# Stage 4 attention: suppression of absent edges in score group 1 moved from the tensor engine to ScalarE and GpSimd, with a new staging buffer

A Trainium2 kernel in raw Bass, reviewed for correctness before it was run.

## The reference

~~~python
import numpy as np
import jax
import jax.numpy as jnp
def _softmax(x, axis=-1):
    return jax.nn.softmax(x, axis=axis)
def _gelu(x):
    return jax.nn.gelu(x, approximate=True)
def _silu(x):
    return jax.nn.silu(x)
def _sigmoid(x):
    return jax.nn.sigmoid(x)
def _layernorm(x, axis=-1, eps=1e-05):
    m = jnp.mean(x, axis=axis, keepdims=True)
    v = jnp.var(x, axis=axis, keepdims=True)
    return (x - m) / jnp.sqrt(v + eps)
def _scatter_add(tgt, idx, src, axis=0):
    return tgt.at[idx].add(src)
def _segment_sum(src, seg, n):
    return jax.ops.segment_sum(src, seg, n)
kernel_name = 'mk_gnn_preln_d2_gnn_r32_5f2463'
def setup_inputs(seed: int=0):
    np.random.seed(seed)
    _w = jnp.asarray
    def _rec_inputs():
        import jax
        import jax.numpy as jnp
        _gk = jax.random.key(seed)
        x = -0.0003713 + 1 * jax.random.normal(jax.random.fold_in(_gk, 1), (3125, 128), jnp.float32)
        _s = jax.random.randint(jax.random.fold_in(_gk, 2), (50000,), 0, 3125, jnp.int32)
        _d = jax.random.randint(jax.random.fold_in(_gk, 3), (50000,), 0, 3125, jnp.int32)
        _loop = jnp.arange(3125, dtype=jnp.int32)
        src = jnp.concatenate([_s, _d, _loop])
        dst = jnp.concatenate([_d, _s, _loop])
        _o = jnp.argsort(dst, stable=True)
        src = src[_o]
        dst = dst[_o]
        edge_weight = jax.random.uniform(jax.random.fold_in(_gk, 12), (103125,), jnp.float32, 0.0, 0.999999)
        return (x, src, dst, edge_weight)
    x, src, dst, edge_weight = _rec_inputs()
    def _L0_gnn_setup():
        import jax, jax.numpy as jnp
        import numpy as np
        N_NODES = 3125
        TAU = 1.0
        key = jax.random.key(seed)
        ks = jax.random.split(key, 7)
        in_c, out_c = (128, 128)
        E = 50000
        x = jax.random.normal(ks[0], (N_NODES, in_c), dtype=jnp.float32)
        edge_index = jax.random.randint(ks[1], (2, E), 0, N_NODES, dtype=jnp.int64)
        time_diffs = jax.random.uniform(ks[2], (E,), dtype=jnp.float32)
        sc = 1.0 / np.sqrt(in_c)
        W_S_w = jax.random.uniform(ks[3], (out_c, in_c), jnp.float32, -sc, sc)
        W_S_b = jax.random.uniform(ks[4], (out_c,), jnp.float32, -sc, sc)
        W_N_w = jax.random.uniform(ks[5], (out_c, in_c), jnp.float32, -sc, sc)
        W_N_b = jax.random.uniform(ks[6], (out_c,), jnp.float32, -sc, sc)
        return {'x': x, 'edge_index': edge_index, 'time_diffs': time_diffs, 'W_S_w': W_S_w, 'W_S_b': W_S_b, 'W_N_w': W_N_w, 'W_N_b': W_N_b}
    _L0_gnn_all = _L0_gnn_setup()
    _L0_gnn_in = {k: v for k, v in _L0_gnn_all.items() if k in ('W_S_w', 'W_S_b', 'W_N_w', 'W_N_b')}
    del _L0_gnn_all
    def _L1_gnn_setup():
        import jax, jax.numpy as jnp
        import numpy as np
        N, E, D_IN, D_OUT = (3125, 25000, 128, 128)
        key = jax.random.key(seed)
        ks = jax.random.split(key, 11)
        s = 1.0 / np.sqrt(D_IN)
        return {'x': jax.random.normal(ks[0], (N, D_IN), jnp.float32), 'edge_index': jax.random.randint(ks[1], (2, E), 0, N, jnp.int64), 'Wq': jax.random.normal(ks[2], (D_IN, D_OUT), jnp.float32) * s, 'bq': jax.random.normal(ks[3], (D_OUT,), jnp.float32) * 0.01, 'Wk': jax.random.normal(ks[4], (D_IN, D_OUT), jnp.float32) * s, 'bk': jax.random.normal(ks[5], (D_OUT,), jnp.float32) * 0.01, 'Wv': jax.random.normal(ks[6], (D_IN, D_OUT), jnp.float32) * s, 'bv': jax.random.normal(ks[7], (D_OUT,), jnp.float32) * 0.01, 'Ws': jax.random.normal(ks[8], (D_IN, D_OUT), jnp.float32) * s, 'bs': jax.random.normal(ks[9], (D_OUT,), jnp.float32) * 0.01}
    _L1_gnn_all = _L1_gnn_setup()
    _L1_gnn_in = {k: v for k, v in _L1_gnn_all.items() if k in ('Wq', 'bq', 'Wk', 'bk', 'Wv', 'bv', 'Ws', 'bs')}
    del _L1_gnn_all
    return {'x': x, 'src': src, 'dst': dst, 'edge_weight': edge_weight, 'L0_gnn_W_S_w': _L0_gnn_in['W_S_w'], 'L0_gnn_W_S_b': _L0_gnn_in['W_S_b'], 'L0_gnn_W_N_w': _L0_gnn_in['W_N_w'], 'L0_gnn_W_N_b': _L0_gnn_in['W_N_b'], 'L1_gnn_Wq': _L1_gnn_in['Wq'], 'L1_gnn_bq': _L1_gnn_in['bq'], 'L1_gnn_Wk': _L1_gnn_in['Wk'], 'L1_gnn_bk': _L1_gnn_in['bk'], 'L1_gnn_Wv': _L1_gnn_in['Wv'], 'L1_gnn_bv': _L1_gnn_in['bv'], 'L1_gnn_Ws': _L1_gnn_in['Ws'], 'L1_gnn_bs': _L1_gnn_in['bs']}
def reference(x, src, dst, edge_weight, L0_gnn_W_S_w, L0_gnn_W_S_b, L0_gnn_W_N_w, L0_gnn_W_N_b, L1_gnn_Wq, L1_gnn_bq, L1_gnn_Wk, L1_gnn_bk, L1_gnn_Wv, L1_gnn_bv, L1_gnn_Ws, L1_gnn_bs):
    import jax
    import jax.numpy as jnp
    def _L0_gnn_ref(x, edge_index, time_diffs, W_S_w, W_S_b, W_N_w, W_N_b):
        import jax, jax.numpy as jnp
        import numpy as np
        N_NODES = 3125
        TAU = 1.0
        row, col = (edge_index[0], edge_index[1])
        self_features = x @ W_S_w.T + W_S_b
        neighbor_features = x[col] @ W_N_w.T + W_N_b
        time_weights = jnp.exp(-time_diffs / TAU)[:, None]
        weighted = neighbor_features * time_weights
        aggregated = jax.ops.segment_sum(weighted, row, num_segments=N_NODES)
        return jax.nn.relu(self_features + aggregated)
    def _L1_gnn_ref(x, edge_index, Wq, bq, Wk, bk, Wv, bv, Ws, bs):
        import jax, jax.numpy as jnp
        import numpy as np
        N, E, D_IN, D_OUT = (3125, 25000, 128, 128)
        src, dst = (edge_index[0], edge_index[1])
        n = x.shape[0]
        d = Wq.shape[1]
        q = x @ Wq + bq
        k = x @ Wk + bk
        v = x @ Wv + bv
        scale = 1.0 / d ** 0.5
        logits = jnp.sum(q[dst] * k[src], axis=-1) * scale
        m = jax.ops.segment_max(logits, dst, num_segments=n)
        ex = jnp.exp(logits - m[dst])
        denom = jax.ops.segment_sum(ex, dst, num_segments=n)
        alpha = ex / denom[dst]
        agg = jax.ops.segment_sum(alpha[:, None] * v[src], dst, num_segments=n)
        out = agg + x @ Ws + bs
        return jax.nn.elu(out)
    edge_index = jnp.stack([src, dst])
    h = jnp.maximum(_layernorm(x, axis=-1), 0.0)
    x = x + _L0_gnn_ref(h, edge_index, edge_weight, L0_gnn_W_S_w, L0_gnn_W_S_b, L0_gnn_W_N_w, L0_gnn_W_N_b)
    h = jnp.maximum(_layernorm(x, axis=-1), 0.0)
    x = x + _L1_gnn_ref(h, edge_index, L1_gnn_Wq, L1_gnn_bq, L1_gnn_Wk, L1_gnn_bk, L1_gnn_Wv, L1_gnn_bv, L1_gnn_Ws, L1_gnn_bs)
    return x
_drawn_inputs = setup_inputs
def setup_inputs(seed=0):
    import zlib
    import numpy as np
    out = dict(_drawn_inputs(seed))
    spreads = {}
    factors = {'L0_gnn_W_S_b': 6.314,
     'L1_gnn_Wq': 8.0,
     'L1_gnn_bq': 200.0,
     'L1_gnn_Wk': 8.0,
     'L1_gnn_bk': 200.0,
     'L1_gnn_bv': 23.578,
     'L1_gnn_bs': 22.398}
    for name, (base, spread) in spreads.items():
        noise = np.random.default_rng([zlib.crc32(name.encode()), seed]).standard_normal(out[name].shape)
        drawn = base * np.exp(spread * noise) if base else spread * noise
        out[name] = jnp.asarray(drawn.astype(out[name].dtype))
    for name, factor in factors.items():
        out[name] = (out[name] * factor).astype(out[name].dtype)
    return out
~~~

## The kernel before

This version passed the check below.

Parts that the change does not touch are left out, as marked.

~~~python
import math
from contextlib import ExitStack
import numpy as np
import concourse.bass as bass
from concourse import mybir
ALU = mybir.AluOpType
ACT = mybir.ActivationFunctionType
AX = mybir.AxisListType.X
F32 = mybir.dt.float32
BF16 = mybir.dt.bfloat16
I32 = mybir.dt.int32
P = 128
N = 3125
D = 128
E = 103125
NT = -(-N // P)
NP = NT * P
EPS = 1e-5
CHUNK = 256
NCH = -(-E // CHUNK)
EP = NCH * CHUNK
EC = EP // P
PAD_NODE = 1 << 20
TAIL = P
SLOTS = P
WIN = SLOTS + 1
REC = 8
R_LO, R_HI, R_W = 2, 3, 4
QN = 32
NQ = NP // (2 * QN)
NB = -(-NQ // 4)
NW = NB
WG = [(0, 2), (2, 3), (5, 3), (8, 3), (11, 2)]
EARLY = 1
KEYS = 2 * NT
GP = 8
PW = 1024 // GP
TWO = 2
BLOCKS = 4
HOTS = BLOCKS + 1
NG = QN // GP
FIELDS = 5
F_KEY, F_LO, F_W = 0, 1, 2
assert sum(n for _, n in WG) == NW
assert EC * P == EP and NQ % 2 == 0 and 2 * KEYS <= PW
TINY = 2.0 ** -60
EULER = math.e
STEEP = 2.0 ** 60
FLOOR = 2.0 ** 60
PC = [(a, min(4, NT - a)) for a in range(0, NT, 4)]
NPC = len(PC)
SLOTS0 = 2 * NG
assert NPC < SLOTS0 and NPC % 2 == 1 and NT % 2 == 1
HC = 5
NC = NT // HC
CW = HC * P
assert NC * HC == NT
SG = [(0, 7), (7, 6), (13, 6), (19, 6)]
NSG = len(SG)
LIFT = 1
LIFTED = SG[LIFT][0] * P
RING = 4
LOOP_FROM, LOOPS = 3, (NT - 4) // RING
LOOP_TO = LOOP_FROM + LOOPS * RING
STEPS = NT + 3
assert sum(n for _, n in SG) == NT and NSG % 2 == 0 and LOOP_TO < NT
TG = [(a, min(4, NT - a)) for a in range(0, NT, 4)]
FD = 640
NF = NP // FD
FH = FD // 2
def build_gnn(nc, x, dst, dst_next, dst_rows, samples, src, edge_weight, ids, consts, slow_iota,
              ws_t, wn_t, wq, wk, wv, wskip, b_s, b_n, bq, bk, bv, b_skip, out):
    outer = ExitStack()
    with outer:
        def sem(name):
            return outer.enter_context(nc.semaphore(name))
        def sb(stack, name, shape, dt=F32):
            return stack.enter_context(nc.sbuf_tensor(name, shape, dt))
        records = nc.dram_tensor("records", (EP + TAIL, REC), BF16).ap()
        gt = nc.dram_tensor("gt", (NT, P, NT, P), F32).ap()
        wt = nc.dram_tensor("wt", (NT, P, NT, P), F32).ap()
        bank = [outer.enter_context(nc.psum_tensor(f"bank{i}", [P, 2, 512], F32)) for i in range(4)]
        def ps(i):
            return bank[i // 2][:, i % 2, :]
        xs = sb(outer, "xs", [P, NT, D])
        hT = sb(outer, "hT", [P, NP])
        hv = sb(outer, "hv", [P, NT, D])
        kT = sb(outer, "kT", [P, NP])
        qT = sb(outer, "qT", [P, NP])
        wts = sb(outer, "wts", [P, 6, D])
        bcol = sb(outer, "bcol", [P, 4])
        brow = sb(outer, "brow", [P, 3, D])
        ident = sb(outer, "ident", [P, P])
        ident_b = sb(outer, "ident_b", [P, P], BF16)
        ones = sb(outer, "ones", [P, P])
        mean = sb(outer, "mean", [P, NT])
# ... lines 97 to 101 left out
        WS_, WN_, WQ_, WK_, WV_, WX_ = range(6)
# ... lines 103 to 142 left out
        xt = sb(win_stack, "xt", [P, FIELDS, NB * P], BF16)
        lo_tab = sb(win_stack, "lo_tab", [P, P, TWO], BF16)
        key_tab = sb(win_stack, "key_tab", [P, KEYS, TWO], BF16)
        ctab = sb(s1, "ctab", [P, 2 * P + KEYS])
        nid = sb(s1, "nid", [P, NW])
        samp_f = sb(s1, "samp_f", [P, NCH])
        nmean = sb(s1, "nmean", [P, NT])
        cnt = sb(s1, "cnt", [P, NW])
        first = sb(s1, "first", [P, NW])
        first_i = sb(s1, "first_i", [P, NW], I32)
        cnt2 = sb(s1, "cnt2", [P, NW])
        start_f = sb(s1, "start_f", [P, NW])
        start_i = sb(s1, "start_i", [P, NW], I32)
        bad = sb(s1, "bad", [P, 2])
        badsum = sb(s1, "badsum", [P, 1])
        dst_i = sb(s1, "dst_i", [P, EC], I32)
        dstn_i = sb(s1, "dstn_i", [P, EC], I32)
        src_i = sb(s1, "src_i", [P, EC], I32)
        w_in = sb(s1, "w_in", [P, EC])
        src_lo = sb(s1, "src_lo", [P, EC], I32)
        src_hi = sb(s1, "src_hi", [P, EC], I32)
        t_f = sb(s1, "t_f", [P, EC])
        rec = sb(s1, "rec", [P, EC, REC], BF16)
        rec32 = rec[:].bitcast(F32)
        rpad = sb(s1, "rpad", [P, REC // 2])
        chunk = sb(s1, "chunk", [P, NW, CHUNK])
        win = sb(s1, "win", [P, NW, WIN * REC], BF16)
        win4 = win[:].rearrange("p k (e f) -> p k e f", f=REC)
        win32 = win[:].bitcast(F32).rearrange("p k (e f) -> p k e f", f=REC // 2)
        ahead = sb(s1, "ahead", [P, NW, SLOTS])
        over = sb(s1, "over", [P, NW])
        xin = sb(s1, "xin", [P, NB, FIELDS, SLOTS], BF16)
        junk = xin[:].rearrange("p a b c -> p (a b c)")[:, 0:6 * NCH].rearrange("p (k c) -> p k c", k=6)
        s1.close()
        s2 = ExitStack()
        oh_lo = sb(s2, "oh_lo", [P, 2, QN // TWO, P, TWO], BF16)
        oh_key = sb(s2, "oh_key", [P, 2, QN // TWO, BLOCKS * KEYS, TWO], BF16)
        gst = sb(s2, "gst", [P, 2, NT, P])
        wst = sb(s2, "wst", [P, 2, P * NT])
        wsb = sb(s2, "wsb", [P, 2, 4 * P])
        hvb = sb(s2, "hvb", [P, 2, D])
        past_gl = sb(s2, "past_gl", [P, (P + KEYS) * (QN - TWO)], BF16)
        xn = sb(s2, "xn", [P, 2, HC, D])
        hc = sb(s2, "hc", [P, CW])
        stats = sb(s2, "stats", [P, HC, 6])
        mv = sb(s2, "mv", [P, HC, 2])
        ln_c = sb(s2, "ln_c", [P, 2, 2, HC])
        s2.close()
        s2f = ExitStack()
        f_dst = sb(s2f, "f_dst", [P, EC])
        f_src = sb(s2f, "f_src", [P, EC])
        f_w = sb(s2f, "f_w", [P, EC])
        f_i = sb(s2f, "f_i", [P, 2, EC], I32)
        f_dnum = sb(s2f, "f_dnum", [P, FD])
        f_snum = sb(s2f, "f_snum", [P, P])
        f_oh = sb(s2f, "f_oh", [P, P])
        f_od = sb(s2f, "f_od", [P, 2, FD])
        f_g = sb(s2f, "f_g", [P, 2, FD])
        s2f.close()
        win_stack.close()
        onehot = sem("onehot")
        groups = sem("groups")
        evacs = sem("evacs")
        st = [sem("st0"), sem("st1")]
        fs_load, fs_exp, fs_cvt, fs_num, fs_oh, fs_used, fs_mm, fs_ev, fs_st, fs_free = (
            sem(n) for n in ("fs_load", "fs_exp", "fs_cvt", "fs_num", "fs_oh", "fs_used", "fs_mm", "fs_ev", "fs_st", "fs_free"))
        s34 = ExitStack()
        vals = sb(s34, "vals", [P, NT, D + 1])
        turned, l0_ev, l0_mm, l0_add, hvb_ready, acc_mm, acc_ev = (
            sem(n) for n in ("turned", "l0_ev", "l0_mm", "l0_add", "hvb_ready", "acc_mm", "acc_ev"))
        fs_wl = [sem("fs_wl0"), sem("fs_wl1")]
        r_turned, ln_step, xn_scaled, xn_ready, ln_std, ln_inv, ln_done, xn_turned, hc_ready = (
            sem(n) for n in ("r_turned", "ln_step", "xn_scaled", "xn_ready", "ln_std", "ln_inv", "ln_done", "xn_turned", "hc_ready"))
        k_mm, q_mm, v_mm, skip_mm, proj_a, proj_v, s_qb = (
            sem(n) for n in ("k_mm", "q_mm", "v_mm", "skip_mm", "proj_a", "proj_v", "s_qb"))
        s4 = ExitStack()
        mx = sb(s4, "mx", [P, P])
        mcol = sb(s4, "mcol", [P, 1])
        diag = sb(s4, "diag", [P, P])
        mbc = sb(s4, "mbc", [P, 2, P])
        rden = sb(s4, "rden", [P, 2, 1])
        pre = sb(s4, "pre", [P, 2, D])
        pos = sb(s4, "pos", [P, 2, D])
        neg = sb(s4, "neg", [P, 2, D])
        res = sb(s4, "res", [P, 2, D])
        sm = sb(s4, "sm", [P, RING, NT * P])
        gl_sb = sb(s4, "gl_sb", [P, RING, NT * P])
        s4.close()
        s34.close()
        absent = hv[:].bitcast(BF16).rearrange("p t f -> p (t f)").rearrange("p (k c) -> p k c", k=2)
        gl = [sem(f"gl{k}") for k in range(RING)]
        absent_ready, lifted = sem("absent_ready"), sem("lifted")
        s_ready, masked, mx_ready, mt_ready, m_ready, dg_ready, mb_ready, mbc_ready = (
            sem(n) for n in ("s_ready", "masked", "mx_ready", "mt_ready", "m_ready", "dg_ready", "mb_ready", "mbc_ready"))
        sub_done, exp_done, num_ready, rd_ready, pre_ready = (
            sem(n) for n in ("sub_done", "exp_done", "num_ready", "rd_ready", "pre_ready"))
        pos_ready, pos_step, elu_exp, out_ready = (sem(n) for n in ("pos_ready", "pos_step", "elu_exp", "out_ready"))
        out_st = [sem("out_st0"), sem("out_st1")]
        block = outer.enter_context(nc.Block())
        def score_bank(g):
            return bank[g % 2][:].rearrange("p a b -> p (a b)")
        def live(t):
            return not isinstance(t, int) or 0 <= t < NT
        def xin_field(f):
            return xin[:, :, f, :]
        def win_field(cell):
            return win4[:, :, 0:SLOTS, cell]
        def pair(i):
            return bank[i][:].rearrange("p a b -> p (a b)")
        @block.sync
        def _(sp):
            sp.dma_start(ctab[:], consts).then_inc(s_const, 16)
            sp.dma_start(nid[:], ids).then_inc(s_const, 16)
            sp.dma_start(dst_i[:], dst.rearrange("(p c) -> p c", p=P)).then_inc(s_dst, 16)
            sp.dma_start(dstn_i[:], dst_next.rearrange("(p c) -> p c", p=P)).then_inc(s_dst, 16)
            sp.dma_start(src_i[:], src.rearrange("(p c) -> p c", p=P)).then_inc(s_src, 16)
            sp.dma_start(w_in[:], edge_weight.rearrange("(p c) -> p c", p=P)).then_inc(s_w, 16)
            sp.wait_ge(s_x0, 1)
            full = (NT - 1) * P
            sp.dma_start(xs[:, 0:NT - 1, :], x[0:full, :].rearrange("(t p) f -> p t f", p=P)).then_inc(s_x, 16)
            sp.dma_start(xs[0:N - full, NT - 1, :], x[full:N, :]).then_inc(s_x, 16)
            for i, w in enumerate((ws_t, wn_t, wq, wk, wv, wskip)):
                sp.dma_start(wts[:, i, :], w).then_inc(s_wts, 16)
            for i, b in enumerate((b_s, bq, bk)):
                sp.dma_start(bcol[:, i:i + 1], b.rearrange("(p a) -> p a", a=1)).then_inc(s_wts, 16)
            for i, b in enumerate((b_n, bv, b_skip)):
                sp.dma_start(brow[:, i, :], b.rearrange("(a f) -> a f", a=1).to_broadcast([P, D])).then_inc(s_wts, 16)
            sp.wait_ge(s_rec, 3)
# ... lines 271 to 282 left out
            def load_w(t, v):
                tile = sp.snap(t) if not isinstance(t, int) else t
                sp.wait_ge(turned, NPC * t + 1)
                sp.dma_start(wst[:, v, :],
# ... lines 287 to 319 left out
            def load_g(t, v):
                tile = t if isinstance(t, int) else sp.snap(t)
                if not isinstance(t, int) or t >= RING:
                    sp.wait_ge(masked, 2 + (t - RING + 1) * NSG)
                sp.dma_start(gl_sb[:, v, :], gt[bass.ds(tile, 1), :, :, :].rearrange("b p h n -> (b p) (h n)")).then_inc(gl[v], 16)
            for t in range(RING):
                load_g(t, t)
            end_stage(sp, 3)
            def store_rows(t, u):
                sp.wait_ge(out_ready, 2 + t + 1)
                if isinstance(t, int):
                    rows = min(P, N - t * P)
                    sp.dma_start(out[t * P:t * P + rows, :], res[0:rows, u, :]).then_inc(out_st[u], 16)
# ... lines 333 to 344 left out
        def _(pool):
# ... lines 346 to 356 left out
                    pool.indirect_dma_start(chunk[:, k, :], None, dst_rows,
                                            bass.IndirectOffsetOnAxis(first_i[:, k:k + 1], 0)).then_inc(s_chunk[g], 16)
            pool.wait_ge(s_recst, 32)
            for g, (a, n) in enumerate(WG):
                pool.wait_ge(s_start, g + 1)
                for k in range(a, a + n):
                    pool.indirect_dma_start(win[:, k, :], None, records,
                                            bass.IndirectOffsetOnAxis(start_i[:, k:k + 1], 0)).then_inc(s_win[g], 16)
            pool.wait_ge(s_flag, 1)
            slow = pool.value_load(flag[0:1, 0:1], min_val=0, max_val=1)
            end_stage(pool, 1)
            end_stage(pool, 2)
            pool.memset(vals[:, :, D:D + 1], 1.0)
            for d in range(NC):
                pool.wait_ge(ln_done, d + 1)
                if d >= 2:
                    pool.wait_ge(xn_turned, d - 1)
                inv, shift = (ln_c[:, d % 2, r, :].unsqueeze(2).to_broadcast([P, HC, D]) for r in range(2))
                pool.tensor_tensor(xn[:, d % 2, :, :], xs[:, d * HC:(d + 1) * HC, :], inv, ALU.mult).then_inc(xn_scaled, 1)
                pool.wait_ge(xn_scaled, d + 1)
                pool.tensor_tensor(xn[:, d % 2, :, :], xn[:, d % 2, :, :], shift, ALU.add).then_inc(xn_ready, 1)
            end_stage(pool, 3)
            def subtract_max(t, v):
                pool.wait_ge(mbc_ready, 1 + t + 1)
                for a, n in SG:
                    part = sm[:, v, a * P:(a + n) * P].rearrange("p (h d) -> p h d", d=P)
                    pool.tensor_tensor(part, part, mbc[:, v % 2:v % 2 + 1, :].to_broadcast([P, n, P]),
                                       ALU.subtract).then_inc(sub_done, 1)
            def elu_rows(t, u, uses):
                pool.wait_ge(pos_ready, t + 1)
                pool.wait_ge(out_st[u], 16 * uses + 16)
                pool.tensor_tensor(res[:, u, :], pos[:, u, :],
                                   xs[:, bass.ds(t, 1), :].rearrange("p t f -> p (t f)"), ALU.add).then_inc(pos_step, 1)
                pool.wait_ge(pos_step, t + 1)
                pool.wait_ge(elu_exp, 3 * t + 3)
                pool.tensor_tensor(res[:, u, :], res[:, u, :], neg[:, u, :], ALU.add).then_inc(out_ready, 1)
            def pool_step(t, v, uses):
                if live(t - 1):
                    subtract_max(t - 1, (v - 1) % RING)
                if live(t - 3):
                    elu_rows(t - 3, (v - 3) % 2, uses)
            for t in range(LOOP_FROM):
                pool_step(t, t % RING, 0)
            with pool.Fori(0, LOOPS) as i:
                for k in range(RING):
                    pool_step(i * RING + LOOP_FROM + k, (LOOP_FROM + k) % RING, i * (RING // 2) + (LOOP_FROM + k - 3) // 2)
            for t in range(LOOP_TO, STEPS):
                pool_step(t, t % RING, (t - 3) // 2)
        @block.scalar
        def _(act):
            act.wait_ge(s_w, 16)
            nc.scalar.activation(w_in[:], w_in[:], ACT.Exp, scale=-1.0).then_inc(s_ewx, 1)
            act.wait_ge(s_init, 6)
            act.wait_ge(s_dst, 32)
            nc.scalar.copy(rec32[:, :, 0], dst_i[:]).then_inc(s_rec, 1)
            act.wait_ge(s_split, 2)
            nc.scalar.copy(rec[:, :, R_LO], src_lo[:]).then_inc(s_rec, 1)
            nc.scalar.activation(rec[:, :, R_HI], src_hi[:], ACT.Identity, bias=1.0).then_inc(s_rec, 1)
            act.wait_ge(s_init, 6)
            act.wait_ge(s_x, 32)
            for t in range(NT):
                nc.scalar.activation(kt3[:, t, :], xs[:, t, :], ACT.Identity, accum_out=nmean[:, t:t + 1]).then_inc(s_sum, 1)
            act.wait_ge(s_ln, 1)
            for t in range(NT):
                nc.scalar.activation(qt3[:, t, :], xs[:, t, :], ACT.Square, bias=nmean[:, t:t + 1],
                                     accum_out=rstd[:, t:t + 1]).then_inc(s_sum, 1)
            act.wait_ge(s_sum, 2 * NT)
            nc.scalar.activation(rstd[:], rstd[:], ACT.Sqrt, bias=eps_col[:, 0:1], scale=1.0 / D).then_inc(s_std, 1)
            act.wait_ge(s_ln, 3)
            for n, (a, k) in enumerate(TG):
                for t in range(a, a + k):
                    ins = nc.scalar.activation(kt3[:, t, :], xs[:, t, :], ACT.Relu, bias=nmean[:, t:t + 1],
                                               scale=mean[:, t:t + 1])
                ins.then_inc(s_xn, 1)
            def copy_turned():
# ... lines 432 to 435 left out
            act.wait_ge(s_const, 32)
            nc.scalar.copy(lo_tab[:], ctab[:, 0:P].unsqueeze(2).to_broadcast([P, P, TWO])).then_inc(s_tab, 1)
            nc.scalar.copy(key_tab[:], ctab[:, 2 * P:2 * P + KEYS].unsqueeze(2).to_broadcast([P, KEYS, TWO])).then_inc(s_tab, 1)
            def take_windows(groups_):
                for a, n in groups_:
# ... lines 441 to 464 left out
            with act.If(slow):
                act.wait_ge(fs_load, 64)
                nc.scalar.activation(f_w[:], f_w[:], ACT.Exp, scale=-1.0).then_inc(fs_exp, 1)
                with act.Fori(0, NF) as c:
                    with act.Fori(0, NT) as h:
                        act.wait_ge(fs_mm, c * NT + h + 1)
                        act.wait_ge(fs_free, c * NT + h + 1)
                        for a in range(2):
                            nc.scalar.activation(f_g[:, 0, a * FH:(a + 1) * FH], ps(a)[:, 0:FH], ACT.Ln,
                                                 bias=tiny_col[:, 0:1], scale=EULER).then_inc(fs_ev, 1)
                            nc.scalar.copy(f_g[:, 1, a * FH:(a + 1) * FH], ps(2 + a)[:, 0:FH]).then_inc(fs_ev, 1)
                def act_turn(s, w):
# ... lines 477 to 483 left out
            with act.Else():
                def evacuate(t, v, uses, j):
                    u, g = j // NG, j % NG
                    if j == 0:
                        act.wait_ge(st[v], uses * 16 + 16)
                        act.wait_ge(turned, NPC * t + 1)
                    act.wait_ge(groups, 2 * NG + t * SLOTS0 + j + 1)
                    cells = pair(g % 2).rearrange("p (j c) -> p j c", c=PW)
                    node = u * 2 * QN + g * 2 * GP
                    counts = cells[:, :, 0:KEYS].rearrange("p j (s h) -> p h j s", s=2)
                    place = gst[:, v, :, node:node + 2 * GP].rearrange("p h (j s) -> p h j s", s=2)
                    nc.scalar.activation(place, counts, ACT.Ln, bias=tiny_col[:, 0:1], scale=EULER).then_inc(evacs, 1)
                    sums = wst[:, v, node * NT:(node + 2 * GP) * NT].rearrange("p (j c) -> p j c", c=KEYS)
                    nc.scalar.copy(sums, cells[:, :, KEYS:2 * KEYS]).then_inc(evacs, 1)
                def act_tile(t, v, uses, before):
                    for j in range(SLOTS0):
                        evacuate(t, v, uses, j)
                        if before and j == 1:
                            act_hv(t - 1, 1 - v)
                        if before and j % 2 == 1:
                            for piece in range(j - 1, min(j + 1, NPC)):
                                act_piece(t - 1, 1 - v, piece)
                act_tile(0, 0, 0, False)
                with act.Fori(0, NT // 2) as i:
                    act_tile(i * 2 + 1, 1, i, True)
                    act_tile(i * 2 + 2, 0, i + 1, True)
                act_hv(NT - 1, 0)
                for j in range(NPC):
                    act_piece(NT - 1, 0, j)
            end_stage(act, 2)
            def root(d):
                act.wait_ge(ln_step, d * 3 + 3)
                nc.scalar.activation(ln_c[:, d % 2, 0, :], mv[:, :, 1], ACT.Sqrt, bias=eps_col[:, 0:1]).then_inc(ln_std, 1)
            def mark_absent(t, v, turn):
                act.wait_ge(gl[v], turn * 16 + 16)
                if not isinstance(t, int) or t >= 2:
                    act.wait_ge(s_ready, (t - 1) * NSG)
                nc.scalar.activation(absent[:, v % 2, LIFTED:], gl_sb[:, v, LIFTED:], ACT.Relu, scale=-STEEP).then_inc(absent_ready, 1)
            root(0)
            root(1)
            act.wait_ge(s_qb, 1)
            for d in range(NC):
                cols = slice(d * CW, (d + 1) * CW)
                act.wait_ge(xn_turned, d + 1)
                nc.scalar.activation(hc[:], pair(1)[:, 0:CW], ACT.Relu).then_inc(hc_ready, 1)
                act.wait_ge(k_mm, d + 1)
                nc.scalar.activation(kT[:, cols], pair(2)[:, 0:CW], ACT.Identity, bias=bcol[:, 2:3]).then_inc(proj_a, 1)
                act.wait_ge(q_mm, d + 1)
                nc.scalar.activation(qT[:, cols], pair(2)[:, 0:CW], ACT.Identity, bias=bcol[:, 3:4],
                                     scale=float(D) ** -0.5).then_inc(proj_a, 1)
                if d + 2 < NC:
                    root(d + 2)
                if d in (1, 3):
                    mark_absent(d // 2, d // 2, 0)
            end_stage(act, 3)
            def act_step(t, v, turn):
                if not live(t - 1) and live(t + 2):
                    mark_absent(t + 2, (v + 2) % RING, turn + (v + 2) // RING)
                if live(t - 1):
                    w, s = (v - 1) % RING, t - 1
                    act.wait_ge(mb_ready, s + 1)
                    act.wait_ge(sub_done, s * NSG + NSG)
                    nc.scalar.copy(mbc[:, w % 2, :], ps(7)[:, 0:P]).then_inc(mbc_ready, 1)
                    for g, (a, n) in enumerate(SG):
                        act.wait_ge(sub_done, 2 * NSG + s * NSG + g + 1)
                        part = sm[:, w, a * P:(a + n) * P]
                        nc.scalar.activation(part, part, ACT.Exp).then_inc(exp_done, 1)
                        if g == NSG - 2 and live(t + 2):
                            mark_absent(t + 2, (v + 2) % RING, turn + (v + 2) // RING)
                if live(t - 3):
                    d, part = t - 3, neg[:, (v - 3) % 2, :]
                    act.wait_ge(pre_ready, 2 + d + 1)
                    act.wait_ge(out_ready, d + 1)
                    nc.scalar.activation(part, pre[:, (v - 3) % 2, :], ACT.Relu, scale=-1.0).then_inc(elu_exp, 1)
                    nc.scalar.activation(pos[:, (v - 3) % 2, :], pre[:, (v - 3) % 2, :], ACT.Relu).then_inc(pos_ready, 1)
                    act.wait_ge(elu_exp, 3 * d + 1)
                    nc.scalar.activation(part, part, ACT.Exp, scale=-1.0).then_inc(elu_exp, 1)
                    act.wait_ge(elu_exp, 3 * d + 2)
                    nc.scalar.activation(part, part, ACT.Identity, bias=-1.0).then_inc(elu_exp, 1)
            for t in range(LOOP_FROM):
                act_step(t, t % RING, t // RING)
# ... lines 565 to 570 left out
        def _(dve):
# ... lines 572 to 576 left out
            V = nc.vector
# ... lines 578 to 594 left out
            step(V.tensor_copy(rec[:, :, R_W], w_in[:]))
            step(V.tensor_tensor(t_f[:], w_in[:], rec[:, :, R_W], ALU.subtract))
            step(V.tensor_copy(rec[:, :, R_W + 1], t_f[:]))
            step(V.tensor_tensor(t_f[:], t_f[:], rec[:, :, R_W + 1], ALU.subtract))
            V.tensor_copy(rec[:, :, R_W + 2], t_f[:]).then_inc(s_recw, 1)
            dve.wait_ge(s_sum, NT)
# ... lines 601 to 623 left out
            def open_windows(g):
# ... lines 625 to 627 left out
                step(V.tensor_tensor(ahead[:, blocks, :], win32[:, blocks, 0:SLOTS, 0],
                                     nid[:, blocks].unsqueeze(2).to_broadcast([P, n, SLOTS]), ALU.subtract))
                V.scalar_tensor_tensor(out=over[:, blocks], in0=win32[:, blocks, SLOTS, 0], scalar=-1.0, in1=nid[:, blocks],
                                       op0=ALU.add, op1=ALU.is_le).then_inc(s_over, 1)
# ... lines 632 to 719 left out
            with dve.Else():
                def quad(t, v, u, pieces, later):
                    q = t * 2 + u
                    dve.wait_ge(groups, (q + 1) * NG)
                    def along(f, n):
                        row = xt[:, f, bass.ds(q * QN, QN)].rearrange("p (m i) -> p m i", i=TWO)
                        return row.unsqueeze(2).to_broadcast([P, QN // TWO, n, TWO])
                    def table(tab, n):
                        return tab[:].unsqueeze(1).to_broadcast([P, QN // TWO, n, TWO])
                    def block(b):
                        return oh_key[:, u, :, b * KEYS:(b + 1) * KEYS, :]
                    V.tensor_tensor(block(0), along(F_KEY, KEYS), table(key_tab, KEYS), ALU.is_equal).then_inc(onehot, 1)
                    for j in pieces:
                        dve_piece(t - 2, v, j)
                    V.tensor_tensor(oh_lo[:, u, :, :, :], along(F_LO, P), table(lo_tab, P), ALU.is_equal).then_inc(onehot, 1)
                    dve.wait_ge(onehot, (t * 2 + u) * HOTS + 1)
                    for w in range(3):
                        V.tensor_tensor(block(1 + w), block(0), along(F_W + w, KEYS), ALU.mult).then_inc(onehot, 1)
                    for j in later:
                        dve_piece(t - 2, v, j)
                def dve_tile(t, v, two_before):
                    quad(t, v, 0, [0, 1] if two_before else [], [2, 3] if two_before else [])
                    quad(t, v, 1, [4, 5] if two_before else [], [6] if two_before else [])
                dve.wait_ge(s_tab, 2)
                dve_tile(0, 0, False)
                dve_tile(1, 1, False)
                with dve.Fori(1, NT // 2) as i:
                    dve_tile(i * 2, 0, True)
                    dve_tile(i * 2 + 1, 1, True)
                dve_tile(NT - 1, 0, True)
                for j in range(NPC):
                    dve_piece(NT - 2, 1, j)
                dve_last_tile()
            end_stage(dve, 2)
            V.tensor_scalar(bcol[:, 3:4], bcol[:, 1:2], float(D) ** -0.5, None, ALU.mult).then_inc(s_qb, 1)
            inverse(0)
            statistics(1)
            for d in range(NC):
                if d + 1 < NC:
                    inverse(d + 1)
                if d + 2 < NC:
                    statistics(d + 2)
                dve.wait_ge(v_mm, d + 1)
                V.tensor_tensor(vals[:, tiles(d), 0:D], rows_in(3), brow[:, 1:2, :].to_broadcast([P, HC, D]),
                                ALU.add).then_inc(proj_v, 1)
                dve.wait_ge(skip_mm, d + 1)
                V.tensor_tensor(hT3[:, tiles(d), :], rows_in(3), brow[:, 2:3, :].to_broadcast([P, HC, D]),
                                ALU.add).then_inc(proj_v, 1)
            end_stage(dve, 3)
            def mask(t, v, g):
                a, n = SG[g]
                dve.wait_ge(s_ready, t * NSG + g + 1)
                if g < LIFT:
                    dve.wait_ge(lifted, t * LIFT + g + 1)
                V.tensor_tensor(sm[:, v, a * P:(a + n) * P], score_bank(g)[:, 0:n * P],
                                gl_sb[:, v, a * P:(a + n) * P], ALU.add).then_inc(masked, 1)
            def lift(t, v, turn, g):
                part = gl_sb[:, v, SG[g][0] * P:(SG[g][0] + SG[g][1]) * P]
                if g == 0:
                    dve.wait_ge(gl[v], turn * 16 + 16)
                V.scalar_tensor_tensor(out=part, in0=part, scalar=STEEP, in1=part, op0=ALU.mult, op1=ALU.min).then_inc(lifted, 1)
            def dve_step(t, v, turn):
                now, before, three = live(t), live(t - 1), live(t - 3)
                u3 = (v - 3) % 2
                if now:
                    dve.wait_ge(gl[v], turn * 16 + 16)
                    dve.wait_ge(num_ready, t + 1)
                    mask(t, v, 0)
                if live(t + 1):
                    lift(t + 1, (v + 1) % RING, turn + (v + 1) // RING, 0)
                if before:
                    dve.wait_ge(mt_ready, t)
                    V.tensor_reduce(mcol[:], ps(6)[:, 0:P], AX, ALU.max).then_inc(m_ready, 1)
                if before:
                    dve.wait_ge(m_ready, t)
                    V.tensor_scalar(diag[:], ident[:], mcol[:, 0:1], -0.5 * FLOOR, ALU.mult, ALU.max).then_inc(dg_ready, 1)
                if three:
                    dve.wait_ge(num_ready, RING + t - 2)
                    V.tensor_scalar(rden[:, u3, :], ps(4 + u3)[:, D:D + 1], 0.5, None, ALU.max).then_inc(rd_ready, 1)
                if now:
                    mask(t, v, 1)
                if three:
                    dve.wait_ge(rd_ready, 2 * (t - 3) + 1)
                    V.reciprocal(rden[:, u3, :], rden[:, u3, :]).then_inc(rd_ready, 1)
                if now:
                    mask(t, v, 2)
                if three:
                    dve.wait_ge(rd_ready, 2 * (t - 3) + 2)
                    dve.wait_ge(out_ready, t - 3 + 1)
                    V.scalar_tensor_tensor(out=pre[:, u3, :], in0=ps(4 + u3)[:, 0:D], scalar=rden[:, u3, :],
                                           in1=hT[:, bass.ds((t - 3) * P, P)], op0=ALU.mult,
                                           op1=ALU.add).then_inc(pre_ready, 1)
                if now:
                    mask(t, v, 3)
                if now:
                    dve.wait_ge(masked, 2 + (t + 1) * NSG)
                    V.tensor_reduce(mx[:], sm[:, v, :].rearrange("p (h d) -> p d h", d=P), AX, ALU.max).then_inc(mx_ready, 1)
            for g in range(LIFT):
                lift(0, 0, 0, g)
            for t in range(LOOP_FROM):
                dve_step(t, t % RING, 0)
            with dve.Fori(0, LOOPS) as i:
                for k in range(RING):
                    dve_step(i * RING + LOOP_FROM + k, (LOOP_FROM + k) % RING, i + (LOOP_FROM + k) // RING)
            for t in range(LOOP_TO, STEPS):
                dve_step(t, t % RING, t // RING)
        @block.tensor
        def _(pe):
            T = nc.tensor
            pe.wait_ge(s_id, 3)
            for n, (a, k) in enumerate(TG):
                pe.wait_ge(s_xn, n + 1)
                if n >= 2:
                    pe.wait_ge(s_hT, n - 1)
                for j in range(k):
                    ins = T.transpose(ps(n % 2)[:, j * P:(j + 1) * P], kt3[:, a + j, :], ident[:])
                ins.then_inc(s_tp, 1)
            def turn_windows(g):
                a, n = WG[g]
                pe.wait_ge(s_xin, (g + 1) * FIELDS)
                for b in range(a, a + n):
                    if b >= 2:
                        pe.wait_ge(s_xtev, b - 1)
                    for f in range(FIELDS):
                        ins = T.transpose(ps(4 + b % 2).bitcast(BF16)[:, f * P:(f + 1) * P], xin[:, b, f, :], ident_b[:])
                    ins.then_inc(s_xt, 1)
            for g in range(EARLY):
                turn_windows(g)
            pe.wait_ge(s_wts, 16 * 12)
            for n, (a, k) in enumerate(TG):
                pe.wait_ge(s_hT, n + 1)
                if n >= 2:
                    pe.wait_ge(s_hnev, n - 1)
                for j in range(k):
                    ins = T.matmul(ps(2 + n % 2)[:, j * D:(j + 1) * D], hT[:, (a + j) * P:(a + j + 1) * P], wts[:, WN_, :],
# ... lines 855 to 930 left out
            with pe.Else():
                def pe_group(t, j):
# ... lines 933 to 936 left out
                    for n in range(GP):
                        m, i = divmod(g * GP + n, TWO)
                        lo = oh_lo[:, u, m, :, i]
                        cells = pair(g % 2)[:, n * PW:n * PW + 2 * KEYS]
                        T.matmul(cells, lo, oh_key[:, u, m, 0:2 * KEYS, i], start=True, stop=False, skip_group_check=True)
                        for w in (1, 2):
                            ins = T.matmul(cells[:, KEYS:2 * KEYS], lo, oh_key[:, u, m, (1 + w) * KEYS:(2 + w) * KEYS, i],
                                           start=False, stop=w == 2, skip_group_check=True)
                    ins.then_inc(groups, 1)
# ... lines 946 to 1001 left out
            def scores(t, v, g):
                a, n = SG[g]
                if g == LIFT:
                    pe.wait_ge(absent_ready, t + 1)
                pe.wait_ge(masked, t * NSG + g + 1)
                for b, e in ((0, 4), (4, n)):
                    if g >= LIFT:
                        T.matmul(score_bank(g)[:, b * P:e * P], minus_b[:], absent[:, v % 2, (a + b) * P:(a + e) * P],
                                 start=True, stop=False, skip_group_check=True)
                    for j in range(b, e):
                        ins = T.matmul(score_bank(g)[:, j * P:(j + 1) * P], kT[:, (a + j) * P:(a + j + 1) * P],
                                       qT[:, bass.ds(t * P, P)], start=g < LIFT, stop=True, skip_group_check=True)
                ins.then_inc(s_ready, 1)
            def values(t, v, g):
                a, n = SG[g]
                pe.wait_ge(exp_done, t * NSG + g + 1)
                if g == 0:
# ... lines 1019 to 1024 left out
            def pe_step(t, v):
                now, before, two = live(t), live(t - 1), live(t - 2)
                following = live(t + 1)
                if before:
                    pe.wait_ge(mx_ready, t)
# ... lines 1030 to 1058 left out
def kernel(x, src, dst, edge_weight, L0_gnn_W_S_w, L0_gnn_W_S_b, L0_gnn_W_N_w, L0_gnn_W_N_b, L1_gnn_Wq, L1_gnn_bq,
# ... lines 1060 to 1064 left out
    ids = np.stack([2 * (P * k + r) for k in range(NW)], 1)
    keys = np.broadcast_to(np.arange(KEYS) + 1, (P, KEYS))
    consts = np.concatenate([np.broadcast_to(r, (P, P)), np.eye(P), keys], 1)
    arrays = {
# ... lines 1069 to 1088 left out
    args = {k: nc.dram_tensor(f"in_{k}", v.shape, mybir.dt.from_np(v.dtype), kind="ExternalInput").ap()
            for k, v in arrays.items()}
    out = nc.dram_tensor("out_0", (N, D), F32, kind="ExternalOutput").ap()
# ... lines 1092 to 1095 left out
~~~

## The change

The change takes the absent-edge matmuls of score group 1 off the tensor engine. ScalarE writes `steep = Relu(-STEEP * gl)` for that group into a two-slot buffer, and GpSimd subtracts it in place from `gl_sb`, so absent cells become hugely negative before DVE adds them to the scores. Group 0 keeps its DVE lift, and groups 2 and 3 keep the `minus_b` matmul. `past_gl` grows so that the layernorm buffers of stage 3 stay clear of `steep`.

~~~diff
--- before.py
+++ after.py
@@ -56,9 +56,9 @@
 CW = HC * P
 assert NC * HC == NT
 SG = [(0, 7), (7, 6), (13, 6), (19, 6)]
 NSG = len(SG)
-LIFT = 1
+LIFT = 2
 LIFTED = SG[LIFT][0] * P
 RING = 4
 LOOP_FROM, LOOPS = 3, (NT - 4) // RING
 LOOP_TO = LOOP_FROM + LOOPS * RING
@@ -180,9 +180,9 @@
         gst = sb(s2, "gst", [P, 2, NT, P])
         wst = sb(s2, "wst", [P, 2, P * NT])
         wsb = sb(s2, "wsb", [P, 2, 4 * P])
         hvb = sb(s2, "hvb", [P, 2, D])
-        past_gl = sb(s2, "past_gl", [P, (P + KEYS) * (QN - TWO)], BF16)
+        past_gl = sb(s2, "past_gl", [P, (P + KEYS) * (QN + TWO)], BF16)
         xn = sb(s2, "xn", [P, 2, HC, D])
         hc = sb(s2, "hc", [P, CW])
         stats = sb(s2, "stats", [P, HC, 6])
         mv = sb(s2, "mv", [P, HC, 2])
@@ -226,13 +226,14 @@
         neg = sb(s4, "neg", [P, 2, D])
         res = sb(s4, "res", [P, 2, D])
         sm = sb(s4, "sm", [P, RING, NT * P])
         gl_sb = sb(s4, "gl_sb", [P, RING, NT * P])
+        steep = sb(s4, "steep", [P, 2, SG[1][1] * P])
         s4.close()
         s34.close()
         absent = hv[:].bitcast(BF16).rearrange("p t f -> p (t f)").rearrange("p (k c) -> p k c", k=2)
         gl = [sem(f"gl{k}") for k in range(RING)]
-        absent_ready, lifted = sem("absent_ready"), sem("lifted")
+        absent_ready, lifted, lifted_p, steep_ready = (sem(n) for n in ("absent_ready", "lifted", "lifted_p", "steep_ready"))
         s_ready, masked, mx_ready, mt_ready, m_ready, dg_ready, mb_ready, mbc_ready = (
             sem(n) for n in ("s_ready", "masked", "mx_ready", "mt_ready", "m_ready", "dg_ready", "mb_ready", "mbc_ready"))
         sub_done, exp_done, num_ready, rd_ready, pre_ready = (
             sem(n) for n in ("sub_done", "exp_done", "num_ready", "rd_ready", "pre_ready"))
@@ -389,9 +390,17 @@
                                    xs[:, bass.ds(t, 1), :].rearrange("p t f -> p (t f)"), ALU.add).then_inc(pos_step, 1)
                 pool.wait_ge(pos_step, t + 1)
                 pool.wait_ge(elu_exp, 3 * t + 3)
                 pool.tensor_tensor(res[:, u, :], res[:, u, :], neg[:, u, :], ALU.add).then_inc(out_ready, 1)
+            def lift_second(t, v):
+                a, n = SG[1]
+                part = gl_sb[:, v, a * P:(a + n) * P]
+                pool.wait_ge(steep_ready, t + 1)
+                pool.tensor_tensor(part, part, steep[:, v % 2, :], ALU.subtract).then_inc(lifted_p, 1)
+            lift_second(0, 0)
             def pool_step(t, v, uses):
+                if live(t + 1):
+                    lift_second(t + 1, (v + 1) % RING)
                 if live(t - 1):
                     subtract_max(t - 1, (v - 1) % RING)
                 if live(t - 3):
                     elu_rows(t - 3, (v - 3) % 2, uses)
@@ -517,8 +526,12 @@
             def mark_absent(t, v, turn):
                 act.wait_ge(gl[v], turn * 16 + 16)
                 if not isinstance(t, int) or t >= 2:
                     act.wait_ge(s_ready, (t - 1) * NSG)
+                if not isinstance(t, int) or t >= 2:
+                    act.wait_ge(lifted_p, t - 1)
+                a, n = SG[1]
+                nc.scalar.activation(steep[:, v % 2, :], gl_sb[:, v, a * P:(a + n) * P], ACT.Relu, scale=-STEEP).then_inc(steep_ready, 1)
                 nc.scalar.activation(absent[:, v % 2, LIFTED:], gl_sb[:, v, LIFTED:], ACT.Relu, scale=-STEEP).then_inc(absent_ready, 1)
             root(0)
             root(1)
             act.wait_ge(s_qb, 1)
@@ -769,9 +782,9 @@
             def mask(t, v, g):
                 a, n = SG[g]
                 dve.wait_ge(s_ready, t * NSG + g + 1)
                 if g < LIFT:
-                    dve.wait_ge(lifted, t * LIFT + g + 1)
+                    dve.wait_ge((lifted, lifted_p)[g], t + 1)
                 V.tensor_tensor(sm[:, v, a * P:(a + n) * P], score_bank(g)[:, 0:n * P],
                                 gl_sb[:, v, a * P:(a + n) * P], ALU.add).then_inc(masked, 1)
             def lift(t, v, turn, g):
                 part = gl_sb[:, v, SG[g][0] * P:(SG[g][0] + SG[g][1]) * P]
@@ -813,10 +826,9 @@
                     mask(t, v, 3)
                 if now:
                     dve.wait_ge(masked, 2 + (t + 1) * NSG)
                     V.tensor_reduce(mx[:], sm[:, v, :].rearrange("p (h d) -> p d h", d=P), AX, ALU.max).then_inc(mx_ready, 1)
-            for g in range(LIFT):
-                lift(0, 0, 0, g)
+            lift(0, 0, 0, 0)
             for t in range(LOOP_FROM):
                 dve_step(t, t % RING, 0)
             with dve.Fori(0, LOOPS) as i:
                 for k in range(RING):
~~~

## The check

The check is the build for the chip, then a run in the instruction-level simulator with its race detector on. The run must end, and the outputs must be finite and agree with the reference within bounds. The ways it can end:

A. it passes
B. a data race: two accesses to the same memory (SBUF, PSUM or DRAM) that nothing orders, a PSUM bank conflict among them
C. a semaphore race: a wait that different increments can meet, or an increment or clear that is not ordered with a wait and can change what the wait sees
D. deadlock or hang: instructions wait on each other for ever, whether the build finds the cycle, the simulator stops, or the run times out
E. NaN or inf turns up in an output or on the way
F. wrong values: finite, but they differ from the reference by more than the check allows
G. a read of memory that was never written or still holds another tile's data, or an access out of bounds
H. the build refuses the kernel: no space, an operand or instruction that the hardware rules do not allow, or a check of the builder such as low-precision accumulation
I. the chip stops the program with an error

## The review, before the run

**SBUF placement of `steep` (riskiest).** ScalarE writes `steep` already in stage 3, through `mark_absent(0)` and `mark_absent(1)`, while `xn`, `hc`, `mv` and `ln_c` are live. Offsets below are plain sums of the sizes, in bytes per partition from the common base of `win_stack` and `s34`.
- `vals` 12900, `mx` through `res` 6156, `sm` 51200 and `gl_sb` 51200 end at 121456. `steep` is 2·768·4 = 6144, so it ends at 127600.
- In `s2`, the window tables end at 17352 and `hvb` ends at 115656. `past_gl` is now 178·34·2 = 12104, so `xn` starts at 127760.
- The gap is 160 bytes by these sums, and it is still 128 if every tensor is rounded to 32 or 64 bytes. With the old `QN - TWO`, `xn` would start at 126336 and overlap.
- The `s2` peak grows by 1424 to about 135.7 kB. With about 70.5 kB of outer tensors this is about 206 kB, below the 208 KiB that the Trainium skill's SBUF page gives as usable.

**`steep` slots.** ScalarE writes slot `v % 2` and Pool reads it after `pool.wait_ge(steep_ready, t + 1)`. The rewrite for tile t needs `act.wait_ge(lifted_p, t - 1)`, which means `lift_second(t-2)` has finished. `RING` is even, so slot parity equals tile parity inside the loops as well.

**`gl_sb` group 1.**
- The DMA write reaches ScalarE through `gl[v]`, Pool through `steep_ready`, and DVE through `(lifted, lifted_p)[g]`.
- The reload waits for `masked` to cover all four masks of tile t-4, and that follows all these accesses.
- The three preparation ranges are disjoint: DVE lift [0, 896), Pool and `steep` [896, 1664), `absent` [1664, 3200).
- The in-place Pool subtract uses identical input and output patterns.

**Counts.**
- `mark_absent` runs for 0 and 1 in stage 3, for 2 at step 0, then for t+2 up to step 22. That is 25 increments of `steep_ready`.
- `lift_second` runs for 0 before the steps, then for t+1 at steps 0 to 23. The Fori covers t = 3..22, so t+1 is at most 23, and step 23 supplies 24. That is 25 increments of `lifted_p`.
- `lifted` still gets one per tile. Each new semaphore has one incrementing engine, in order.

**Deadlock.**
- Pool step t first waits for `mark_absent(t+1)`, issued in ScalarE step t-1 after exp group 2 of tile t-2. That exp needs `subtract_max(t-2)` from Pool step t-1, which is earlier.
- The same `mark_absent` needs all scores of tile t-1. Those need mask(t-1, 1), hence `lift_second(t-1)` in Pool step t-2.
- Its own `lifted_p` wait needs `lift_second(t-1)` too.
- At the start, scores(0, 3) need mask(0, 1), which needs `lift_second(0)`; that needs only the stage 3 `mark_absent(0)`.
- For stores on the sync queue, ELU of tile S already sat behind `mark_absent(S+5)` on ScalarE. The new need for the load of S+4 is weaker.

**PSUM.** Group 1 now issues single matmuls with `start=True, stop=True` on disjoint 128-column ranges, as group 0 already did. Groups 2 and 3 still open with the `minus_b` matmul and then accumulate. `absent` is written from column 1664, and PE reads it from there only. The wait on `absent_ready` moves to g == 2, the first reader.

**Numerics.** A present cell has gl of about 1 or more, so Relu gives 0 and gl is unchanged. An absent cell has gl of about -41.6, so `steep` is about 4.8e19 and the result about -4.8e19, finite in fp32. This matches group 0's `min(part * STEEP, part)`. An empty column is still held by `-0.5 * FLOOR` and the 0.5 denominator floor.

**Shapes and engines.** `SG[1][1] * P` = 768 matches the slice. GpSimd touches SBUF only.

**Least trust.** The gap of 128 to 160 bytes between `steep` and `xn` deserves the least trust, followed by the elided body of `pe_step`, which may order groups by `LIFT`. The PE wait on `absent_ready`, now at a later group, should not hurt there.

A 92%, B 2%, C 0.5%, D 2.5%, E 0.5%, F 1%, G 0.5%, H 0.8%, I 0.2%

Forecast: A

## The result

The version passed the check. It also gave the right result on a Trainium2 chip.

## An earlier try

An earlier version of this change failed with a data race:

~~~text
RaceCondition: Single-core race (core 0)
WRITE(steep) without proper synchronization with prior op READ(xn) which is PE instruction #5825, but this WRITE is only synchronized with PE instructions through #5819.
Prior Instruction I-4997 :  PE Matmult wait:S[xn_ready]>=5 out=[dt.float32@bank1_set:[[1024, 128], [1, 128]]] in=[dt.float32@ident_set:[[128, 128], [1, 128]], dt.float32@xn_set:[[1280, 128], [1, 128]]] start_tensor_calc=True stop_tensor_calc=True is_transpose=True tile_size=(128, 128) tile_position=(0, 0) 
Current Instruction I-1348 : ACT Activation wait:S[gl1]>=16 out=[dt.float32@steep_set+768:[[1536, 128], [1, 768]]] in=[dt.float32@gl_sb_set+4096:[[12800, 128], [1, 768]], 0, -1152921504606847000, 0] func=ActivationFunctionType.Relu  update:S[steep_ready]++1
~~~

From that version to this one:

~~~diff
--- before.py
+++ after.py
@@ -175,19 +175,19 @@
         junk = xin[:].rearrange("p a b c -> p (a b c)")[:, 0:6 * NCH].rearrange("p (k c) -> p k c", k=6)
         s1.close()
         s2 = ExitStack()
         oh_lo = sb(s2, "oh_lo", [P, 2, QN // TWO, P, TWO], BF16)
         oh_key = sb(s2, "oh_key", [P, 2, QN // TWO, BLOCKS * KEYS, TWO], BF16)
         gst = sb(s2, "gst", [P, 2, NT, P])
         wst = sb(s2, "wst", [P, 2, P * NT])
         wsb = sb(s2, "wsb", [P, 2, 4 * P])
         hvb = sb(s2, "hvb", [P, 2, D])
-        past_gl = sb(s2, "past_gl", [P, (P + KEYS) * (QN - TWO)], BF16)
+        past_gl = sb(s2, "past_gl", [P, (P + KEYS) * (QN + TWO)], BF16)
         xn = sb(s2, "xn", [P, 2, HC, D])
         hc = sb(s2, "hc", [P, CW])
         stats = sb(s2, "stats", [P, HC, 6])
         mv = sb(s2, "mv", [P, HC, 2])
         ln_c = sb(s2, "ln_c", [P, 2, 2, HC])
         s2.close()
         s2f = ExitStack()
         f_dst = sb(s2f, "f_dst", [P, EC])
         f_src = sb(s2f, "f_src", [P, EC])
~~~

## Which parts matter

Each of these was run through the same check:

- the change without its part at lines 393 to 394 (from `def pool_step(t, v, uses):`) of the kernel before: deadlocked ("DeadlockException: Deadlock detected! / simulate(): machine quiescent with 52 timeline(s) still parked — deadlock: /   core 0 I-1340: parked on SemWait { wait: SyncWait { sync_type: semaphore, id: 193, ant_name: Some("s_ready"), wait_mode: sem_ge_imm, wait_value: Some(4), wait_reg: None }, receive_overhead_ns: 4 }")
- the change without its part at lines 521 to 521 (from `nc.scalar.activation(absent[:, v % 2, LIFTED:], gl_sb[:, v, LIFTED:], `) of the kernel before: deadlocked ("DeadlockException: Deadlock detected! / simulate(): machine quiescent with 57 timeline(s) still parked — deadlock: /   core 0 I-1358: parked on SemWait { wait: SyncWait { sync_type: semaphore, id: 193, ant_name: Some("s_ready"), wait_mode: sem_ge_imm, wait_value: Some(4), wait_reg: None }, receive_overhead_ns: 8 }")

## Why

**Placement of `steep`.** `mark_absent(0)` and `mark_absent(1)` run inside ScalarE's stage 3 loop, so `steep` is written while `xn` and its neighbours are live, and only addresses keep them apart.
- From the common base, as plain sums of the sizes, `vals` (12900 bytes per partition), `mx` to `res` (6156), `sm` (51200) and `gl_sb` (51200) put `steep` at 121456 to 127600. Its slot 1 starts at 124528.
- On the other stack, `hvb` ends at 115656. `past_gl` with `(QN + TWO)` takes 178·34·2 = 12104 bytes, so `xn` starts at 127760, 160 bytes past `steep`.
- With `(QN - TWO)`, `xn` started at 126336 by these sums. Slot 1 of `steep` then covered about its first 1,300 bytes, which lie in slot 0 of `xn`.

The earlier try decides this. It reported a write at `steep_set+768`, which is slot 1, against a PE transpose reading `xn` at offset 0. The write carries `S[gl1]>=16`, so it is `mark_absent(1)`, issued at `d == 3`. The transpose waits on `S[xn_ready]>=5`, the fifth `xn` block, which is slot 0. ScalarE's last wait for PE before the write was `act.wait_ge(q_mm, d + 1)`, which leaves the next block's transposes free. The only difference from that version is the `past_gl` line. A factor of plain `QN` would put `xn` at about 127,050, still more than 500 bytes inside `steep` (not run).

**The hand-over from ScalarE to Pool to DVE.** ScalarE reads `gl_sb` group 1 and increments `steep_ready`. Pool waits with `pool.wait_ge(steep_ready, t + 1)` and subtracts in place. DVE waits with `dve.wait_ge((lifted, lifted_p)[g], t + 1)`. All 25 tiles are served: `mark_absent` runs for 0 and 1 in stage 3 and for 2 to 24 in the steps, and `lift_second` runs for 0 before the steps and for 1 to 24 at steps 0 to 23.

The two runs with a part left out show that the chain is needed.
- Without the Pool part, `lifted_p` stays 0. DVE passes `mask(0, 0)` and stops in `mask(0, 1)`.
- PE's `scores` for group 3 of tile 0 comes next. It waits for `masked` at 4, which with the two starting counts needs `mask(0, 1)`, so `s_ready` cannot reach 4.
- ScalarE's `mark_absent(2)` in step 0 then waits for `s_ready` at 4, the value in the message. DVE's own wait for 4, in `mask(0, 3)`, lies later in its code than the place where it stopped.
- Without the ScalarE part, Pool stops in `lift_second(0)` on `steep_ready`, and the rest of the chain is the same.

**Reuse of a `steep` slot.** The rewrite for tile t needs `act.wait_ge(lifted_p, t - 1)`, so `lift_second(t - 2)` has finished. The older wait `act.wait_ge(s_ready, (t - 1) * NSG)` already implies this: the last scores of tile t-2 need `mask(t - 2, 1)`, which needs that lift. Whether the race detector would accept the older wait alone was not run.

**Reload of `gl_sb`.** `sp.wait_ge(masked, 2 + (t - RING + 1) * NSG)` requires all four masks of tile t-4. Each group's mask comes after the DVE lift (group 0), the Pool write (group 1) or the ScalarE read (groups 2 and 3) of that group.

**Numbers.** An absent cell holds about -41.6, so `steep` is about 4.8e19 and the difference about -4.8e19, the same size as group 0's `min` form. A present cell holds about 1 or more, so `steep` is 0 there.

**PSUM.** Group 1 now has one matmul per 128 columns with `start=g < LIFT`, so nothing accumulates and the cleared bits do not matter.

The evidence does not settle which other single waits are needed, nor the smallest safe `past_gl`.

## On a chip

This version also gave the right result on a Trainium2 chip, so what stays open is mainly time. The Trainium skill's SBUF page says that a VectorE instruction with two SBUF inputs, such as `lift` with `part` twice, contends with a GpSimd instruction that reads SBUF, such as the subtract in `lift_second`. No timing is shown.

## The review in hindsight

The forecast was right. The deciding step was laying both stacks out in bytes: "`steep` is 2·768·4 = 6144, so it ends at 127600", against "so `xn` starts at 127760". Its remark "With the old `QN - TWO`, `xn` would start at 126336 and overlap" describes the fault that the earlier try then showed as a race between `steep` and `xn`.

The deadlock section also holds. Its chain from scores(0, 3) through mask(0, 1) and `lift_second(0)` to the stage 3 `mark_absent(0)` is the one that broke in both runs with a part left out.

One refinement: the review rests the reuse of a `steep` slot on the `lifted_p` wait alone, although by its own chain the `s_ready` wait in `mark_absent` already covers it. This changes nothing in the verdict.

## What to carry to other kernels

When a buffer is added to a scope that reuses the bytes of an earlier scope, add up the byte offsets of both and compare the new range with everything still live at its first write, which may come a stage early. A padding tensor that keeps two scopes apart may have to grow when a buffer is added on the other side.

When work moves to another engine through a new semaphore, count its increments over prologue, loop and tail, and follow the first tile through every engine. Here, leaving out either producer stopped tile 0.
